# Latent network of cross-attention and feed-forward layers over 6404 context rows

A Trainium2 kernel in Tile, and a series of changes to it. Each change is traced through the code, then its result is given.

The kernel keeps 1024 latent rows in `self.x` and adds attention and feed-forward results to them stage by stage. `attn_softmax` walks eight pairs of heads over 51 key chunks: TensorE forms scores from `kS` and `qS` in the banks `x_ps` and `y_ps`, ScalarE takes `Exp` into `pt`, and TensorE sums values and denominators in `o`. A bf16 pass, `max_group`, finds each query's largest score for a coming pair in 104 groups; `max_to_rows` adds the negated maximum to rows 32 and 96 of `qS`, against rows of ones in `kS`. `more_max` spreads these groups over the steps, and `later` holds work for the end of a given step. PE, Activation and DVE keep the written order under `manual_schedule`, and Tile sets every wait.

## The kernel

This version passes the check below. Parts that the changes do not touch are left out, as marked.

~~~python
from contextlib import ExitStack
import numpy as np
import concourse.bass as bass
import concourse.tile as tile
from concourse import bass_isa, mybir
from concourse.bass import ds, ts
from concourse.masks import make_identity
F32 = mybir.dt.float32
F32R = mybir.dt.float32r
BF16 = mybir.dt.bfloat16
I32 = mybir.dt.int32
U8 = mybir.dt.uint8
AF = mybir.ActivationFunctionType
ALU = mybir.AluOpType
AX = mybir.AxisListType
PSUM = bass.MemoryType.PSUM
P = 128
S = 1024
NT = S // P
HALF = 512
D = 128
NC = 6404
NH = 16
MASKED = -1.0e20
def chunks(n, size):
    return [(i, min(size, n - i)) for i in range(0, n, size)]
class Net:
    def __init__(self, ctx, tc, a, out):
        self.tc, self.nc, self.a, self.out = tc, tc.nc, a, out
        nc = self.nc
        self.const = ctx.enter_context(tc.tile_pool(name="const", bufs=1))
        self.small = ctx.enter_context(tc.tile_pool(name="small", bufs=3))
        self.xp = ctx.enter_context(tc.tile_pool(name="xp", bufs=1))
        self.ps_o = self.ps_s = self.ps_m = self.ps_pair = None
        self.ident = self.const.tile([P, P], F32, name="ident")
        make_identity(nc, self.ident)
        self.identb = self.const.tile([P, P], BF16, name="identb")
        nc.vector.tensor_copy(self.identb, self.ident)
        self.ones = self.const.tile([P, P], F32, name="ones")
        nc.vector.memset(self.ones, 1.0)
        self.nhalf = self.const.tile([P, NT], F32, name="nhalf")
        nc.vector.memset(self.nhalf, -0.5)
        self.cols = self.const.tile([P, a["cols"].shape[1]], F32, name="cols")
        nc.sync.dma_start(out=self.cols, in_=a["cols"])
        self.x = self.const.tile([P, NT, D], F32, name="x")
        nc.sync.dma_start(out=self.x, in_=a["x"].rearrange("(t p) d -> p t d", p=P))
    def col(self, name, i=0, n=1):
        at = COLS[name][0] + i
        return self.cols[:, at : at + n]
    def o_tile(self):
        return self.ps_o.tile([P, 2, HALF], F32, tag="o", name="o_ps")
    def s_tile(self):
        return self.ps_s.tile([P, 2, HALF], F32, tag="s", name="s_ps")
    def m_tile(self):
        if self.ps_pair is not None:
            return self.pair_tile()[:, 0]
        return self.ps_m.tile([P, HALF], F32, tag="m", name="m_ps")
    def pair_tile(self):
        return self.ps_pair.tile([P, 2, HALF], F32, tag="pair", name="pair_ps")
    def common_banks(self, st):
        tc = self.tc
        self.ps_pair = None
        self.ps_o = st.enter_context(tc.tile_pool(name="ps_o", bufs=1, space=PSUM))
        self.ps_s = st.enter_context(tc.tile_pool(name="ps_s", bufs=2, space=PSUM))
        self.ps_m = st.enter_context(tc.tile_pool(name="ps_m", bufs=2, space=PSUM))
    def rstd(self, var, eps, n, rows=P):
        nc = self.nc
        ve = self.small.tile([P, NT], F32, tag="ve", name="ve")
        nc.vector.tensor_scalar_add(ve[:rows, :n], var, eps)
        r = self.small.tile([P, NT], F32, tag="rstd", name="rstd")
        nc.gpsimd.tensor_tensor(r[:rows, :n], ve[:rows, :n], self.nhalf[:rows, :n], ALU.pow)
        return r
    def stats(self, src, n, rows=P):
        nc = self.nc
        st = self.small.tile([P, NT, 6], F32, tag="st", name="st")
        mv = self.small.tile([P, NT, 2], F32, tag="mv", name="mv")
        for i in range(n):
            nc.vector.bn_stats(st[:rows, i], src[:rows, i])
            nc.vector.bn_aggr(mv[:rows, i], st[:rows, i])
        return mv
    def layernorm(self, dst, src, n, eps=1e-5, rows=P):
        nc = self.nc
        mv = self.stats(src, n, rows)
        r = self.rstd(mv[:rows, :n, 1], eps, n, rows)
        for i in range(n):
            nc.vector.tensor_scalar(
                dst[:rows, i], src[:rows, i], mv[:rows, i, 0:1], r[:rows, i : i + 1],
                ALU.subtract, ALU.mult,
            )
    def transposed(self, src, n, rows=P):
        m = self.m_tile()
        for i in range(n):
            self.nc.tensor.transpose(
                m[:, i * rows : (i + 1) * rows], src[:rows, i], self.ident[:rows, :rows]
            )
        return m
    def normed(self):
        nc = self.nc
        xn = self.xp.tile([P, NT, D], F32, tag="xn", name="xn")
        xnT = self.xp.tile([P, S], F32, tag="xnT", name="xnT")
        self.layernorm(xn, self.x, NT)
        for half in range(2):
            m = self.transposed(xn[:, 4 * half : 4 * half + 4], 4)
            nc.vector.tensor_copy(xnT[:, ts(half, HALF)], m)
        return xn, xnT
    def add_projected(self, attnT, w):
        nc = self.nc
        for half in range(2):
            y = self.m_tile()
            for i in range(4):
                nc.tensor.matmul(
                    y[:, ts(i, P)], attnT[:, ts(4 * half + i, P)], w, start=True, stop=True
                )
            xs = self.x[:, 4 * half : 4 * half + 4, :]
            nc.vector.tensor_tensor(xs, y.rearrange("p (t d) -> p t d", d=D), xs, ALU.add)
    def load_context(self, pool, dst):
        nc, ctxd = self.nc, self.a["ctx"]
        for c0, n in chunks(NC // P * P, 4 * P):
            raw = pool.tile([P, 4, D], F32, tag="raw", name="raw")
# ... lines 120 to 124 left out
        raw = pool.tile([P, 4, D], F32, tag="raw", name="raw")
# ... lines 126 to 129 left out
    def attn0(self):
        nc, tc, a = self.nc, self.tc, self.a
        NK = NC + S
        DH = 64
        blocks = chunks(NK, HALF)
        keys = chunks(NK, P)
        NB = len(blocks)
        with ExitStack() as st:
            self.common_banks(st)
            big = st.enter_context(tc.tile_pool(name="a0big", bufs=1))
            kvT = big.tile([P, NK], F32, name="kvT")
            kT = [big.tile([66, NK], F32, name=f"kT{i}") for i in range(2)]
            kTb = big.tile([66, NK], BF16, name="kTb")
            qa = [big.tile([66, S], F32, name=f"qa{i}") for i in range(2)]
            qb = big.tile([66, S], BF16, name="qb")
            v = [big.tile([P, len(keys), DH + 1], F32, name=f"v{i}") for i in range(2)]
            wq = big.tile([P, NH * DH], F32, name="wq0")
            wkv = big.tile([P, 2 * NH * DH], F32, name="wkv0")
            wout = big.tile([P, NH // 2, D], F32, name="wout0")
# ... lines 149 to 158 left out
            with tc.tile_pool(name="a0mask", bufs=2) as mp:
                W = NC // 4
                for at in range(0, NC, W):
                    m8 = mp.tile([1, W], U8, name="m8")
                    nc.sync.dma_start(out=m8, in_=a["mask"][:, at : at + W])
                    bias = mp.tile([1, W], F32, name="bias")
                    nc.vector.tensor_scalar(bias, m8, -1.0, -MASKED, ALU.add, ALU.mult)
                    biasb = mp.tile([1, W], BF16, name="biasb")
# ... lines 167 to 170 left out
                zero = mp.tile([1, S], F32, name="zero", bufs=1)
                nc.vector.memset(zero, 0.0)
                zerob = mp.tile([1, S], BF16, name="zerob", bufs=1)
# ... lines 174 to 177 left out
            with tc.tile_pool(name="a0raw", bufs=3) as rawp:
                def normed_keys(raw, c0, n, rows):
                    xn = rawp.tile([P, 4, D], F32, tag="rawn", name="rawn")
                    self.layernorm(xn, raw, n, rows=rows)
                    m = self.transposed(xn, n, rows)
                    nc.scalar.activation(
                        kvT[:, c0 : c0 + n * rows], m[:, : n * rows], AF.Identity,
                        scale=self.col("g1"), bias=self.col("b1"),
                    )
                self.load_context(rawp, normed_keys)
            lat = self.xp.tile([P, NT, D], F32, tag="xn", name="lat")
            self.layernorm(lat, self.x, NT)
            latn = self.xp.tile([P, NT, D], F32, tag="xnT", name="latn")
# ... lines 191 to 197 left out
            pr = st.enter_context(tc.tile_pool(name="a0p", bufs=2))
            def prepare(h):
# ... lines 200 to 233 left out
                mx = self.small.tile([P, NT, NB], F32, tag="mx0", name="mx0", bufs=2)
# ... lines 235 to 242 left out
                ng = self.small.tile([P, NT], F32, tag="ng0", name="ng0", bufs=2)
# ... lines 244 to 256 left out
            for h in range(NH):
# ... lines 258 to 260 left out
                def values(c, n, pt):
                    for half in range(2):
                        nc.tensor.matmul(
                            o[: DH + 1, half], vh[:n, c, :], pt[:n, half],
                            start=c == 0, stop=c == len(keys) - 1,
                        )
                last = None
                for c, (at, n) in enumerate(keys):
# ... lines 269 to 274 left out
                    pt = pr.tile([P, 2, HALF], F32, tag="p", name="pt", bufs=3)
# ... lines 276 to 284 left out
                ob = pr.tile([DH + 1, 2, HALF], F32, tag="ob", name="ob")
                nc.vector.tensor_copy(ob, o[: DH + 1])
                nc.vector.reciprocal(ob[DH : DH + 1], ob[DH : DH + 1])
                if h % 2 == 0:
                    attnT = pr.tile([P, S], F32, tag="attnT", name="attnT", bufs=1)
# ... lines 290 to 301 left out
    def ranks_below(self, pool, sc, n, k):
        nc = self.nc
        later = pool.tile([P, n, n], F32, name="later")
# ... lines 305 to 309 left out
        beats = pool.tile([P, NT, n, n], F32, name="beats")
        ties = pool.tile([P, NT, n, n], F32, name="ties")
# ... lines 312 to 321 left out
        sel = pool.tile([P, NT, n], F32, name="sel")
# ... lines 323 to 325 left out
    def router(self, xnT, w, n):
        m = self.m_tile()
        m3 = m[:, : NT * 16].rearrange("p (t e) -> p t e", e=16)
        for t in range(NT):
            self.nc.tensor.matmul(m3[:, t, :n], xnT[:, ts(t, P)], w, start=True, stop=True)
        return m3[:, :, :n]
    def exp_shifted(self, pool, lg, n, name):
        nc = self.nc
        mx = pool.tile([P, NT], F32, name=name + "mx")
        nc.vector.tensor_reduce(mx, lg, AX.X, ALU.max)
        e = pool.tile([P, NT, n], F32, name=name)
        nc.vector.tensor_tensor(e, lg, mx.unsqueeze(2).to_broadcast([P, NT, n]), ALU.subtract)
        nc.scalar.activation(e, e, AF.Exp)
        return e
    def over_sum(self, pool, e, n, name, eps=0.0):
        nc = self.nc
        sm = pool.tile([P, NT], F32, name=name)
        nc.vector.tensor_reduce(sm, e, AX.X, ALU.add)
        if eps:
            nc.vector.tensor_scalar_add(sm, sm, eps)
        nc.vector.reciprocal(sm, sm)
        nc.vector.tensor_tensor(e, e, sm.unsqueeze(2).to_broadcast([P, NT, n]), ALU.mult)
    def weights_transposed(self, pool, cw, n):
        nc = self.nc
        cT = pool.tile([n, S], F32, name="cT")
        for half in range(2):
            m = self.m_tile()
            for i in range(4):
                nc.tensor.transpose(m[:n, ts(i, P)], cw[:, 4 * half + i], self.ident)
            nc.vector.tensor_copy(cT[:, ts(half, HALF)], m[:n])
        return cT
    def add_weighted(self, y, half, cw, e):
        for i in range(4):
            t = 4 * half + i
            self.nc.vector.scalar_tensor_tensor(
                self.x[:, t], y[:, ts(i, P)], cw[:, t, e : e + 1], self.x[:, t], ALU.mult, ALU.add
            )
    def ffn0(self):
        nc, tc, a = self.nc, self.tc, self.a
        E = 15
        with ExitStack() as st:
            self.common_banks(st)
            wp = st.enter_context(tc.tile_pool(name="f0w", bufs=1))
            hp = st.enter_context(tc.tile_pool(name="f0h", bufs=2))
            gw = wp.tile([P, E], F32, name="gw")
            w1 = wp.tile([P, E, 256], F32, name="w1")
            w2 = wp.tile([P, E, D], F32, name="w2")
            sw1 = wp.tile([P, 512], F32, name="sw1")
            sw2 = wp.tile([P, 2, D], F32, name="sw2")
            fb2 = wp.tile([E + 1, D], F32, name="fb2")
# ... lines 376 to 382 left out
            for e in range(E):
                nc.gpsimd.tensor_scalar_mul(w2[:, e], w2[:, e], self.col("L0_mult", e))
            for k in range(2):
                nc.gpsimd.tensor_scalar_mul(sw2[:, k], sw2[:, k], self.col("L0_smult", k))
            xn, xnT = self.normed()
            sc = self.exp_shifted(wp, self.router(xnT, gw, E), E, "sc")
            self.over_sum(wp, sc, E, "scsum")
            sel = self.ranks_below(wp, sc, E, 3)
            cw = wp.tile([P, NT, E + 1], F32, name="cw")
# ... lines 392 to 396 left out
            def geglu(wx, wg, bx, bg):
                hx, hg = self.s_tile(), self.s_tile()
                for ps, w in ((hg, wg), (hx, wx)):
                    for half in range(2):
                        nc.tensor.matmul(
                            ps[:, half], w, xnT[:, ts(half, HALF)], start=True, stop=True
                        )
                g = hp.tile([P, 2, HALF], F32, tag="g", name="g")
                nc.scalar.activation(g, hg, AF.Gelu, bias=bg)
                act = hp.tile([P, 2, HALF], F32, tag="act", name="act", bufs=4)
                nc.vector.scalar_tensor_tensor(act, hx, bx, g, ALU.add, ALU.mult)
                return act.rearrange("p h q -> p (h q)")
            shared = [
                geglu(
                    sw1[:, ts(k, P)], sw1[:, ts(2 + k, P)],
                    self.col("L0_sb1", k), self.col("L0_sb1", 2 + k),
                )
                for k in range(2)
# ... lines 415 to 425 left out
            for e in range(E):
                act = geglu(
                    w1[:, e, :P], w1[:, e, P:], self.col("L0_b1", 2 * e), self.col("L0_b1", 2 * e + 1)
                )
                for half in range(2):
# ... lines 431 to 437 left out
    def attn_softmax(self, ctxT, L, bo=None):
        nc, tc, a = self.nc, self.tc, self.a
        ET = mybir.EngineType
        blocks = chunks(NC, HALF)
        keys = chunks(NC, P)
        NB, NK = len(blocks), len(keys)
        NKP = NK * P
        PAIRS = NH // 2
        VW = 9
        KR = 33
        scale = 8.0**-0.5
        with ExitStack() as st:
            self.ps_pair = st.enter_context(tc.tile_pool(name=f"a{L}ps_m", bufs=2, space=PSUM))
            ps_x = st.enter_context(tc.tile_pool(name=f"a{L}ps_x", bufs=1, space=PSUM))
            ps_y = st.enter_context(tc.tile_pool(name=f"a{L}ps_y", bufs=1, space=PSUM))
            ps_o = st.enter_context(tc.tile_pool(name=f"a{L}ps_o", bufs=1, space=PSUM))
            dram = st.enter_context(
                tc.tile_pool(name=f"a{L}dram", bufs=1, space=bass.MemoryType.DRAM)
            )
            big = st.enter_context(tc.tile_pool(name=f"a{L}big", bufs=1))
            pr = st.enter_context(tc.tile_pool(name=f"a{L}p", bufs=2))
            kd = dram.tile([2, P, NC], F32, name="kd")
            qd = dram.tile([2, P, S], F32, name="qd")
            kS = [big.tile([P, NKP], F32R, name=f"kS{i}") for i in range(2)]
            qS = [big.tile([P, S], F32R, name=f"qS{i}") for i in range(2)]
            kb = big.tile([P, NC], BF16, name="kb")
            v = big.tile([P, NK, NH * VW + 24], F32, name="v")
            qbf = big.tile([P, S], BF16, name="qbf")
            mneg = big.tile([P, NT, P], F32, name="mneg")
            wq = big.tile([P, P], F32, name="wq")
            wk = big.tile([P, P], F32, name="wk")
            wv = big.tile([P, P], F32, name="wv")
            won = big.tile([P, D], F32, name="won")
            wo = big.tile([P, PAIRS, D], F32, name="wo")
            sel = big.tile([4, P], F32, name="selr")
            bqs = big.tile([P, 1], F32, name="bqs")
# ... lines 474 to 476 left out
            bot = big.tile([P, D], F32, name="bot")
            if bo is not None:
                nc.sync.dma_start(out=bot, in_=bo.partition_broadcast(P))
            for t in kS:
                nc.gpsimd.memset(t[:, NC:].bitcast(F32), 0.0)
                for g in range(2):
                    r = 64 * g + 32
                    nc.gpsimd.memset(t[r : r + 1, :NC].bitcast(F32), 1.0)
            for t in qS:
                nc.gpsimd.memset(t.bitcast(F32), 0.0)
            nc.gpsimd.memset(mneg, 0.0)
            nc.gpsimd.memset(v[:, :, NH * VW :], 1.0)
            v4 = v[:, :, : NH * VW].rearrange("p c (h w) -> p c h w", w=VW)
            nc.gpsimd.memset(v4[:, :, :, 8], 1.0)
            st.enter_context(
                tc.manual_schedule(engines={ET.PE, ET.Activation, ET.DVE})
            )
            bvr = pr.tile([P, P], F32, name="bvr", bufs=1)
            nc.vector.tensor_scalar_mul(bvr, self.ones, self.col(f"L{L}_bv"))
            nc.vector.tensor_scalar_mul(bqs, self.col(f"L{L}_bq"), scale)
            xn, xnT = self.normed()
            cb = self.m_tile()
# ... lines 499 to 511 left out
            q32 = pr.tile([P, S], F32, tag="px", name="q32", bufs=3)
            nc.scalar.activation(
                q32, m.rearrange("p h q -> p (h q)"), AF.Identity, scale=scale, bias=bqs
            )
            nc.vector.tensor_copy(qbf, q32)
            qh = pr.tile([P, S], F32, tag="px", name="qh", bufs=3)
            nc.vector.tensor_copy(qh.bitcast(F32R), q32)
            nc.vector.tensor_tensor(q32, q32, qh, ALU.subtract)
            nc.sync.dma_start(out=qd[0], in_=qh)
            nc.sync.dma_start(out=qd[1], in_=q32)
            def load_parts(p):
                for g in range(2):
                    f = slice(8 * p + 64 * g, 8 * p + 64 * g + 8)
                    r = 64 * g + 32
                    nc.gpsimd.memset(qS[p % 2][r : r + 1].bitcast(F32), 0.0)
                    for i in range(4):
                        r = 64 * g + 8 * i
                        nc.sync.dma_start(
                            out=qS[p % 2][r : r + 8].bitcast(F32), in_=qd[i % 2, f]
                        )
                        nc.sync.dma_start(
                            out=kS[p % 2][r : r + 8, :NC].bitcast(F32), in_=kd[i // 2, f]
                        )
            mxs, qzs = {}, {}
            def max_group(p, i):
                if i == 0:
                    mxs[p] = self.small.tile([P, NT, NB, 2], F32, tag="mx", name="mx", bufs=2)
                    qzs[p] = pr.tile([P, S], BF16, tag="qz", name="qz")
                    nc.gpsimd.tensor_scalar_mul(qzs[p], qbf, self.col("pair", p))
                b, t = divmod(i, NT)
                at, n = blocks[b]
                m = self.pair_tile()
                for g in range(2):
                    r = slice(64 * g, 64 * g + 64)
                    nc.tensor.matmul(
                        m[:, g, :n], qzs[p][r, ts(t, P)], kb[r, at : at + n],
                        start=True, stop=True,
                    )
                nc.vector.tensor_reduce(mxs[p][:, t, b], m[:, :, :n], AX.X, ALU.max)
            def max_found(p):
                nc.vector.tensor_reduce(
                    mneg.rearrange("p t (g r) -> p t g r", r=64)[:, :, :, 32],
                    mxs.pop(p).rearrange("p t b g -> p t g b"), AX.X, ALU.max, negate=True,
                )
            def max_to_rows(p):
                m = self.pair_tile()
                for t in range(NT):
                    nc.tensor.transpose(m[:, t // 4, ts(t % 4, P)], mneg[:, t], self.ident)
                q = qS[p % 2]
                nc.vector.tensor_tensor(
                    q, m.rearrange("p h q -> p (h q)"), q.bitcast(F32), ALU.add
                )
            for b0 in range(0, NB, 2):
# ... lines 565 to 567 left out
                s = ps_x.tile([P, 2, HALF], F32, tag="x", name="x_ps")
                flat = s.rearrange("p h q -> p (h q)")
                for j, (c0, w) in enumerate(some):
                    nc.tensor.matmul(
                        s[:, j, :w], wk, ctxT[:, c0 : c0 + w], start=True, stop=True
                    )
                bk = self.col(f"L{L}_bk")
                nc.scalar.activation(kb[:, at : at + n], flat[:, :n], AF.Identity, bias=bk)
                k32 = pr.tile([P, 2 * HALF], F32, tag="px", name="k32", bufs=3)
                nc.scalar.activation(k32[:, :n], flat[:, :n], AF.Identity, bias=bk)
                kh = pr.tile([P, 2 * HALF], F32, tag="px", name="kh", bufs=3)
                nc.gpsimd.tensor_copy(kh[:, :n].bitcast(F32R), k32[:, :n])
                nc.gpsimd.tensor_tensor(k32[:, :n], k32[:, :n], kh[:, :n], ALU.subtract)
                nc.sync.dma_start(out=kd[0, :, at : at + n], in_=kh[:, :n])
                nc.sync.dma_start(out=kd[1, :, at : at + n], in_=k32[:, :n])
# ... lines 583 to 587 left out
            for c0 in range(0, NK, 8):
                some = keys[c0 : c0 + 8]
                s = ps_x.tile([P, 2, HALF], F32, tag="x", name="x_ps")
# ... lines 591 to 602 left out
            max_to_rows(0)
            per_pair = NB * NT
            ahead = 8
            made = [per_pair]
            later = {}
            def more_max():
                p, i = divmod(made[0], per_pair)
                if p >= PAIRS:
                    return
                max_group(p, i)
                made[0] += 1
                if i == per_pair - 1:
                    max_found(p)
                    later.setdefault(step + 2, []).append(lambda: max_to_rows(p))
            def values(p, c, o, pts):
                n = keys[c][1]
                for j in range(4):
                    h = p + PAIRS * (j % 2)
                    nc.tensor.matmul(
                        o[32 * j : 32 * j + 32], v[:n, c, ds(VW * h, 32)], pts[j][:n],
                        start=c == 0, stop=c == NK - 1,
                    )
            def out_of_banks(o):
                ob = pr.tile([P, HALF], F32, tag="ob", name="ob")
                nc.scalar.copy(ob, o)
                dr = pr.tile([P, 16], F32, tag="dr", name="dr")
                dd = dram.tile([4, HALF], F32, tag="dd", name="dd", bufs=2)
                nc.sync.dma_start(
                    out=dd, in_=ob.rearrange("(j r) n -> j r n", r=32)[:, 8]
                )
                nc.sync.dma_start(out=dr, in_=dd.rearrange("j (a e) -> (j a) e", e=16))
                return ob, dr
            def inverted(dr):
                nc.vector.reciprocal(dr, dr)
                rr = pr.tile([4, HALF], F32, tag="rr", name="rr")
                rd = dram.tile([4, HALF], F32, tag="rd", name="rd", bufs=2)
                nc.sync.dma_start(out=rd.rearrange("j (a e) -> (j a) e", e=16), in_=dr)
                nc.sync.dma_start(out=rr, in_=rd)
                return rr
            def normalized(ob, rr):
                m = self.m_tile()
                nc.tensor.matmul(m, sel, rr, start=True, stop=True)
                nc.vector.tensor_tensor(ob, m, ob, ALU.mult)
            def projected(p, ob):
                y = self.pair_tile()
                for i in range(4):
                    for half in range(2):
                        r = slice(64 * half, 64 * half + 64)
                        nc.tensor.matmul(
                            y[:, half, ts(i, P)], ob[r, ts(i, P)], wo[r, p],
                            start=True, stop=True,
                        )
                x = self.x.rearrange("p t d -> p (t d)")
                nc.vector.tensor_tensor(x, y.rearrange("p h q -> p (h q)"), x, ALU.add)
            def finish(p, o, at):
                got = {}
                def first():
                    got["ob"], got["dr"] = out_of_banks(o)
                def second():
                    got["rr"] = inverted(got["dr"])
                def third():
                    normalized(got["ob"], got["rr"])
                def fourth():
                    projected(p, got["ob"])
                first()
                for i, f in ((3, second), (6, third), (7, fourth)):
                    later.setdefault(at + i, []).append(f)
                if p + 2 < PAIRS:
                    later.setdefault(at + 5, []).append(lambda: load_parts(p + 2))
            order = ("SMSMSP", "SMSMP", "SMSMSP")
            step = 0
            waiting = []
            accs = {}
            for _ in range(ahead):
                more_max()
            tiles = []
            for p in range(PAIRS):
                accs[p] = None
                pending = [(c, j) for c in range(NK) for j in range(4)]
                place = {}
                for c in range(NK):
                    for what in order[c % 3]:
                        if what == "M":
                            more_max()
                        elif what == "S":
# ... lines 688 to 690 left out
                            if two:
                                s = ps_x.tile([P, 2, HALF], F32, tag="x", name="x_ps")
                                pt = pr.tile([P, 2, HALF], F32, tag="px", name="px", bufs=3)
                            else:
                                s = ps_y.tile([P, 1, HALF], F32, tag="y", name="y_ps")
                                pt = pr.tile([P, 1, HALF], F32, tag="py", name="py", bufs=3)
                            for i, (c1, j) in enumerate(some):
                                half, g = divmod(j, 2)
                                r = slice(64 * g, 64 * g + KR)
                                nc.tensor.matmul(
                                    s[:, i], kS[p % 2][r, ts(c1, P)],
                                    qS[p % 2][r, ts(half, HALF)], start=True, stop=True,
                                )
                                place[c1, j] = pt[:, i]
                            nc.scalar.activation(pt[:n], s[:n], AF.Exp)
                        elif waiting:
                            pp, cc, pts = waiting.pop(0)
                            if accs[pp] is None:
                                accs[pp] = ps_o.tile([P, HALF], F32, tag="o", name="o_ps")
                            values(pp, cc, accs[pp], pts)
                            if cc == NK - 1:
                                finish(pp, accs[pp], step)
                    waiting.append((p, c, [place[c, j] for j in range(4)]))
                    if made[0] < per_pair + ahead + (step + 1) * per_pair / NK:
                        more_max()
                    for f in later.pop(step, ()):
                        f()
                    step += 1
            pp, cc, pts = waiting.pop(0)
            values(pp, cc, accs[pp], pts)
            finish(pp, accs[pp], step)
            for at in sorted(later):
                for f in later[at]:
                    f()
        self.ps_pair = None
    def hidden(self, hp, xnT, w1, b1, e):
        nc = self.nc
        h = hp.tile([P, 4, S], F32, tag="h", name="h")
        for k in range(4):
# ... lines 730 to 734 left out
            nc.scalar.activation(
                h[:, k], s.rearrange("p h q -> p (h q)"), AF.Gelu, bias=self.col(b1, 4 * e + k)
            )
        return h
    def expert_weights(self, wp, L, e):
        w1 = wp.tile([P, 512], F32, tag="w1", name="w1")
        w2 = wp.tile([P, 4, D], F32, tag="w2", name="w2")
        self.nc.sync.dma_start(out=w1, in_=self.a[f"L{L}_ffn_w1"][e])
        self.nc.scalar.dma_start(
            out=w2, in_=self.a[f"L{L}_ffn_w2"][e].rearrange("(k f) d -> f k d", f=P)
        )
        return w1, w2
    def ffn1(self):
        nc, tc, a = self.nc, self.tc, self.a
        E = 8
        with ExitStack() as st:
            self.common_banks(st)
            cp = st.enter_context(tc.tile_pool(name="f1c", bufs=1))
            wp = st.enter_context(tc.tile_pool(name="f1w", bufs=3))
            hp = st.enter_context(tc.tile_pool(name="f1h", bufs=2))
            wr = cp.tile([P, E], F32, name="wr")
            br = cp.tile([P, E], F32, name="br")
            b2 = cp.tile([E, D], F32, name="b2")
# ... lines 758 to 761 left out
            sc = cp.tile([P, NT, E], F32, name="sc")
# ... lines 763 to 780 left out
    def attn_heads(self, ctxT):
        nc, tc, a = self.nc, self.tc, self.a
        keys = chunks(NC, P)
        scale = 8.0**-0.5
        with ExitStack() as st:
            self.common_banks(st)
            big = st.enter_context(tc.tile_pool(name="a2big", bufs=1))
            pr = st.enter_context(tc.tile_pool(name="a2p", bufs=2))
            kT = big.tile([P, NC], F32, name="kT")
            kTb = big.tile([P, NC], BF16, name="kTb")
            qz = big.tile([P, 4, S], F32, name="qz")
            qn = big.tile([P, 4, S], BF16, name="qn")
            vz = [big.tile([P, 4 * 136], F32, name=f"vz{i}") for i in range(2)]
            wq = big.tile([P, 4, P], F32, name="wq")
            wk = big.tile([P, D], F32, name="wk")
            wv = big.tile([P, D], F32, name="wv")
            wo = big.tile([P, D], F32, name="wo")
            for t, name in ((wq, "wq"), (wk, "wk"), (wv, "wv"), (wo, "wo")):
                nc.sync.dma_start(out=t, in_=a[f"L2_{name}"])
            for t in vz:
                nc.gpsimd.memset(t, 0.0)
            xn, xnT = self.normed()
            for j in range(4):
                for half in range(2):
                    m = self.m_tile()
                    nc.tensor.matmul(m, wq[:, j], xnT[:, ts(half, HALF)], start=True, stop=True)
                    nc.vector.tensor_scalar_mul(qz[:, j, ts(half, HALF)], m, scale)
                    nc.gpsimd.tensor_scalar_mul(
                        qn[:, j, ts(half, HALF)], qz[:, j, ts(half, HALF)], -1.0
# ... lines 810 to 816 left out
            steps = [(c, at, n, half) for c, (at, n) in enumerate(keys) for half in range(2)]
            def rows(i):
                g = i % 4
                return i // 4, g, slice(32 * g, 32 * g + 32)
            def least_part(step, k, low):
                c, at, n, half = step
                s = self.s_tile()
# ... lines 824 to 831 left out
                else:
                    nc.vector.tensor_tensor(low[:n], s[:n], low[:n], ALU.min)
            def exp_part(step, k, mneg, e):
                c, at, n, half = step
                s = self.s_tile()
# ... lines 837 to 847 left out
            def least(step, low):
                n = step[2]
                mneg = pr.tile([P, HALF], BF16, tag="mneg", name="mneg")
                if n < P:
                    nc.vector.memset(mneg, 0.0)
                nc.vector.tensor_tensor(mneg[:n], low[:n, 0], low[:n, 1], ALU.min)
                return mneg
            def share(step, e):
                n = step[2]
                t = pr.tile([P, 8, HALF], F32, tag="t", name="t", bufs=1)
# ... lines 858 to 867 left out
            def make_values(c, at, n):
                z = vz[c % 2]
                m = self.m_tile()
                nc.tensor.matmul(m[:n, :D], ctxT[:, at : at + n], wv, start=True, stop=True)
                dst = z.rearrange("p (j x) -> p j x", x=136)[:n, :, :P]
                dst = dst.rearrange("p j (g y) -> p j g y", y=32)[:, :, :, :8]
                src = m[:n, :D].rearrange("p (g j d) -> p j g d", g=4, j=4)
                for j in range(4):
                    nc.vector.tensor_copy(dst[:, j], src[:, j])
            def values(step, e):
                c, at, n, half = step
                if half == 0:
                    make_values(c, at, n)
                z = vz[c % 2]
                for i in range(NH):
                    j, g, r = rows(i)
                    nc.tensor.matmul(
                        o[r, half], z[:n, ds(P * j + 32 * g, 32)], e[:n, i],
                        start=c == 0 and j == 0, stop=c == len(keys) - 1 and j == 3,
                    )
            def new_low():
                return pr.tile([P, 2, HALF], F32, tag="low", name="low")
# ... lines 890 to 894 left out
            for i, step in enumerate(steps):
                after = steps[i + 1] if i + 1 < len(steps) else None
                e = pr.tile([P, NH, HALF], F32, tag="e", name="e")
# ... lines 898 to 909 left out
            ob = pr.tile([P, 2, HALF], F32, tag="ob", name="ob", bufs=1)
            nc.vector.tensor_copy(ob, o)
            self.add_projected(ob.rearrange("p h q -> p (h q)"), wo)
    def global_scale(self, sp, w, name):
        nc = self.nc
        m = sp.tile([P, 1], F32, name=name)
        nc.vector.tensor_reduce(m, w, AX.X, ALU.max, apply_absolute_value=True)
        gs = sp.tile([P, 1], F32, name=name + "s")
        nc.gpsimd.partition_all_reduce(gs, m, P, bass_isa.ReduceOp.max)
        nc.vector.reciprocal(gs, gs)
        nc.vector.tensor_scalar_mul(gs, gs, 448.0 * 6.0)
        return gs
    def inverse(self, sp, gs, name):
        r = sp.tile([P, 1], F32, name=name)
        self.nc.vector.reciprocal(r, gs)
        return r
    def quantize(self, qp, w, n, gs, igs):
# ... lines 927 to 929 left out
        def sm(tag):
            return qp.tile([P, 64], F32, tag=tag, name=tag)[:, :nb]
# ... lines 932 to 944 left out
        big = [qp.tile([P, S], F32, tag=f"q{i}", name=f"q{i}")[:, :n] for i in range(2)]
# ... lines 946 to 966 left out
    def ffn2(self):
        nc, tc, a = self.nc, self.tc, self.a
        FF = 512
        with ExitStack() as st:
            self.common_banks(st)
            sp = st.enter_context(tc.tile_pool(name="f2s", bufs=1))
            qp = st.enter_context(tc.tile_pool(name="f2q", bufs=2))
            hp = st.enter_context(tc.tile_pool(name="f2h", bufs=2))
            sin = sp.tile([P, 2], F32, name="sin")
# ... lines 976 to 978 left out
            for name in ("gate", "up"):
                raw[name] = sp.tile([P, 4, D], F32, name=name)
# ... lines 981 to 983 left out
            raw["down"] = sp.tile([P, 4, D], F32, name="down")
# ... lines 985 to 987 left out
            isin = sp.tile([P, 2], F32, name="isin")
            nc.vector.reciprocal(isin, sin)
            wT = {}
            for name, w in raw.items():
# ... lines 992 to 994 left out
                wT[name] = sp.tile([P, FF], F32, name=name + "T")
                nc.vector.tensor_copy(wT[name], self.transposed(w, 4))
            xn = self.xp.tile([P, NT, D], F32, tag="xn", name="xn")
            self.layernorm(xn, self.x, NT)
            self.quantize(qp, xn.rearrange("p t d -> p (t d)"), S, sin[:, 0:1], isin[:, 0:1])
            xqT = self.xp.tile([P, S], F32, tag="xnT", name="xqT")
# ... lines 1001 to 1003 left out
            for t2 in range(NT // 2):
                h = hp.tile([P, 2, FF], F32, tag="h", name="h")
                for i in range(2):
# ... lines 1007 to 1012 left out
                    g = hp.tile([P, FF], F32, tag="g", name="g")
# ... lines 1014 to 1016 left out
                for i in range(2):
                    t = 2 * t2 + i
                    hT = hp.tile([P, FF], F32, tag="hT", name="hT")
# ... lines 1020 to 1029 left out
    def ffn3(self):
        nc, tc, a = self.nc, self.tc, self.a
        E = 8
        with ExitStack() as st:
            self.common_banks(st)
            cp = st.enter_context(tc.tile_pool(name="f3c", bufs=1))
            wp = st.enter_context(tc.tile_pool(name="f3w", bufs=3))
            hp = st.enter_context(tc.tile_pool(name="f3h", bufs=2))
            wr = cp.tile([P, E], F32, name="wr")
            b2 = cp.tile([1, E, D], F32, name="b2")
            gam = cp.tile([P, E, D], F32, name="gam")
            beta = cp.tile([E, D], F32, name="beta")
# ... lines 1042 to 1046 left out
            lg = cp.tile([P, NT, E], F32, name="lg")
# ... lines 1048 to 1054 left out
            for e in range(E):
                w1, w2 = self.expert_weights(wp, 3, e)
                h = self.hidden(hp, xnT, w1, "L3_b1", e)
                res = hp.tile([P, NT, D], F32, tag="res", name="res")
                for half in range(2):
                    y = self.m_tile()
                    for i in range(4):
# ... lines 1062 to 1066 left out
                        nc.tensor.matmul(yt, self.ones[:1, :], b2[:, e], start=False, stop=True)
                    tt = slice(4 * half, 4 * half + 4)
                    nc.vector.tensor_tensor(
                        res[:, tt], y.rearrange("p (t d) -> p t d", d=D), xn[:, tt], ALU.add
# ... lines 1071 to 1073 left out
                rg = self.small.tile([P, NT], F32, tag="rg", name="rg")
                nc.vector.tensor_tensor(rg, r, cw[:, :, e], ALU.mult)
                for t in range(NT):
                    nc.vector.tensor_scalar(
                        res[:, t], res[:, t], mv[:, t, 0:1], rg[:, t : t + 1],
                        ALU.subtract, ALU.mult,
                    )
                nc.vector.tensor_tensor(
# ... lines 1082 to 1084 left out
    def run(self, stages):
# ... lines 1086 to 1090 left out
        with ExitStack() as st:
            cp = st.enter_context(tc.tile_pool(name="ctxp", bufs=1))
            if stages & {2, 4, 6}:
                ctxT = cp.tile([P, NC], F32, name="ctxT")
                with tc.tile_pool(name="ctxraw", bufs=3) as rawp, ExitStack() as banks:
                    self.common_banks(banks)
                    def keep(raw, c0, n, rows):
                        m = self.transposed(raw, n, rows)
                        nc.scalar.copy(ctxT[:, c0 : c0 + n * rows], m[:, : n * rows])
                    self.load_context(rawp, keep)
            if 2 in stages:
# ... lines 1102 to 1113 left out
COLS = {}
def _columns(inputs):
    i = inputs
    parts = {
# ... lines 1118 to 1129 left out
        "pair": np.tile(np.repeat(np.eye(8, dtype=np.float32), 8, axis=0), (2, 1)),
    }
    at = 0
    for name, p in parts.items():
        COLS[name] = (at, p.shape[1])
        at += p.shape[1]
    return np.concatenate(list(parts.values()), 1)
def _by_group(w):
    w = np.asarray(w)
    out = np.zeros((w.shape[1], P, 4), w.dtype)
    for h in range(NH):
        out[:, 8 * h : 8 * h + 8, h % 4] = w[8 * h : 8 * h + 8].T
    return out
def _out_rows(w):
    w = np.asarray(w)
    out = np.zeros((P, NH // 2, w.shape[1]), w.dtype)
    for h in range(NH):
        g, p = divmod(h, NH // 2)
        for half in range(2):
            r = 64 * half + 32 * g
            out[r : r + 8, p] = w[8 * h : 8 * h + 8]
    return out
def arrays(inputs):
    i = {k: np.asarray(v) for k, v in inputs.items()}
    parts = lambda w: np.ascontiguousarray(w.transpose(0, 2, 1))
    den = np.repeat(np.eye(4, dtype=np.float32), 32, axis=1)
    out = {
        "x": i["x"][0], "ctx": i["ctx_1024"][0], "mask": i["mask_BxS2_bk0"],
# ... lines 1158 to 1161 left out
        "L0_s1T": i["L0_ffn_s_fc1_w"].T, "L0_s2T": i["L0_ffn_s_fc2_w"].T,
        "L0_b2": np.concatenate([i["L0_ffn_fc2_b"], i["L0_ffn_s_fc2_b"][None]]),
        "L1_wq": i["L1_xattn_q_w"].T, "L1_wk": i["L1_xattn_k_w"].T,
        "L1_wv": i["L1_xattn_v_w"].T, "L1_won": i["L1_xattn_out_w"].T,
# ... lines 1166 to 1168 left out
        "L3_wq": i["L3_xattn_Wq"].T, "L3_wk": i["L3_xattn_Wk"].T,
        "L3_wv": i["L3_xattn_Wv"].T, "L3_won": np.eye(P, dtype=np.float32),
        "L3_wo": _out_rows(np.eye(P, dtype=np.float32)),
    }
    for name in (
# ... lines 1174 to 1177 left out
    ):
        out[name] = i[name]
    return {k: np.ascontiguousarray(v) for k, v in out.items()}
def program(nc, ins, stages=frozenset(range(8))):
    aps = {
        k: nc.dram_tensor(f"in_{k}", v.shape, mybir.dt.from_np(v.dtype), kind="ExternalInput").ap()
        for k, v in ins.items()
    }
    out = nc.dram_tensor("out_x", (S, D), F32, kind="ExternalOutput").ap()
    with tile.TileContext(nc) as tc, ExitStack() as ctx:
        Net(ctx, tc, aps, out).run(set(stages))
def kernel(**inputs):
    import concourse.bacc as bacc
    from concourse.bass_utils import run_bass_kernel_spmd
    nc = bacc.Bacc("TRN2", target_bir_lowering=False, num_devices=1)
    ins = arrays(inputs)
    program(nc, ins)
    r = run_bass_kernel_spmd(nc, [{f"in_{k}": v for k, v in ins.items()}], core_ids=[0])
    return r.results[0]["out_x"].reshape(1, S, D)
~~~

## The check

Each version is built for the chip and then run in the instruction-level simulator with its race detector on. The run must end, and the outputs must be finite and agree with the reference within bounds. A version can fail by a data race (a PSUM bank conflict among them), a semaphore race, a deadlock, NaN or inf, wrong values, a read of memory that it has not written, or a refusal by the build. The simulator fills memory that was never written with NaN and refuses most reads of bytes that still belong to an earlier tile. Tile gives a tile its slot at its first write; tiles of one tag take their slots in the order in which the code first writes them, while other ready work may be reordered; a deadlock over slots is found when the kernel is built.

## Change 1, to the kernel above

~~~diff
--- before.py
+++ after.py
@@ -457,11 +457,13 @@
             big = st.enter_context(tc.tile_pool(name=f"a{L}big", bufs=1))
             pr = st.enter_context(tc.tile_pool(name=f"a{L}p", bufs=2))
             kd = dram.tile([2, P, NC], F32, name="kd")
-            qd = dram.tile([2, P, S], F32, name="qd")
+            kbd = dram.tile([P, NC], BF16, name="kbd")
             kS = [big.tile([P, NKP], F32R, name=f"kS{i}") for i in range(2)]
             qS = [big.tile([P, S], F32R, name=f"qS{i}") for i in range(2)]
             kb = big.tile([P, NC], BF16, name="kb")
+            qb = big.tile([P, S], BF16, name="qb")
             v = big.tile([P, NK, NH * VW + 24], F32, name="v")
+            qhl = big.tile([P, 2, S], F32R, name="qhl")
             qbf = big.tile([P, S], BF16, name="qbf")
             mneg = big.tile([P, NT, P], F32, name="mneg")
             wq = big.tile([P, P], F32, name="wq")
@@ -509,43 +511,51 @@
                 nc.tensor.matmul(
                     m[:, half], wq, xnT[:, ts(half, HALF)], start=True, stop=True
                 )
-            q32 = pr.tile([P, S], F32, tag="px", name="q32", bufs=3)
+            q32 = pr.tile([P, S], F32, name="q32", bufs=1)
             nc.scalar.activation(
                 q32, m.rearrange("p h q -> p (h q)"), AF.Identity, scale=scale, bias=bqs
             )
             nc.vector.tensor_copy(qbf, q32)
-            qh = pr.tile([P, S], F32, tag="px", name="qh", bufs=3)
-            nc.vector.tensor_copy(qh.bitcast(F32R), q32)
-            nc.vector.tensor_tensor(q32, q32, qh, ALU.subtract)
-            nc.sync.dma_start(out=qd[0], in_=qh)
-            nc.sync.dma_start(out=qd[1], in_=q32)
+            nc.vector.tensor_copy(qhl[:, 0], q32)
+            nc.vector.tensor_tensor(qhl[:, 1], q32, qhl[:, 0].bitcast(F32), ALU.subtract)
+            def rows(p, g):
+                h = 2 * p + g
+                r = 64 * g + 32 * (p % 2)
+                return slice(8 * h, 8 * h + 8), slice(r, r + 8)
+            def load_q(p):
+                for g in range(2):
+                    f, r = rows(p, g)
+                    nc.sync.dma_start(out=qb[r], in_=qbf[f])
+            def load_kb(p):
+                for g in range(2):
+                    f, r = rows(p, g)
+                    nc.sync.dma_start(out=kb[r], in_=kbd[f])
             def load_parts(p):
                 for g in range(2):
-                    f = slice(8 * p + 64 * g, 8 * p + 64 * g + 8)
+                    f, _ = rows(p, g)
                     r = 64 * g + 32
                     nc.gpsimd.memset(qS[p % 2][r : r + 1].bitcast(F32), 0.0)
                     for i in range(4):
                         r = 64 * g + 8 * i
                         nc.sync.dma_start(
-                            out=qS[p % 2][r : r + 8].bitcast(F32), in_=qd[i % 2, f]
+                            out=qS[p % 2][r : r + 8].bitcast(F32), in_=qhl[f, i % 2].bitcast(F32)
                         )
                         nc.sync.dma_start(
                             out=kS[p % 2][r : r + 8, :NC].bitcast(F32), in_=kd[i // 2, f]
                         )
-            mxs, qzs = {}, {}
+            for p in range(2):
+                load_q(p)
+            mxs = {}
             def max_group(p, i):
                 if i == 0:
                     mxs[p] = self.small.tile([P, NT, NB, 2], F32, tag="mx", name="mx", bufs=2)
-                    qzs[p] = pr.tile([P, S], BF16, tag="qz", name="qz")
-                    nc.gpsimd.tensor_scalar_mul(qzs[p], qbf, self.col("pair", p))
                 b, t = divmod(i, NT)
                 at, n = blocks[b]
                 m = self.pair_tile()
                 for g in range(2):
-                    r = slice(64 * g, 64 * g + 64)
+                    _, r = rows(p, g)
                     nc.tensor.matmul(
-                        m[:, g, :n], qzs[p][r, ts(t, P)], kb[r, at : at + n],
-                        start=True, stop=True,
+                        m[:, g, :n], qb[r, ts(t, P)], kb[r, at : at + n], start=True, stop=True
                     )
                 nc.vector.tensor_reduce(mxs[p][:, t, b], m[:, :, :n], AX.X, ALU.max)
             def max_found(p):
@@ -572,7 +582,13 @@
                         s[:, j, :w], wk, ctxT[:, c0 : c0 + w], start=True, stop=True
                     )
                 bk = self.col(f"L{L}_bk")
-                nc.scalar.activation(kb[:, at : at + n], flat[:, :n], AF.Identity, bias=bk)
+                kbc = pr.tile([P, 2 * HALF], BF16, tag="kbc", name="kbc")
+                nc.scalar.activation(kbc[:, :n], flat[:, :n], AF.Identity, bias=bk)
+                for p in range(2):
+                    for g in range(2):
+                        f, r = rows(p, g)
+                        nc.sync.dma_start(out=kb[r, at : at + n], in_=kbc[f, :n])
+                nc.sync.dma_start(out=kbd[:, at : at + n], in_=kbc[:, :n])
                 k32 = pr.tile([P, 2 * HALF], F32, tag="px", name="k32", bufs=3)
                 nc.scalar.activation(k32[:, :n], flat[:, :n], AF.Identity, bias=bk)
                 kh = pr.tile([P, 2 * HALF], F32, tag="px", name="kh", bufs=3)
@@ -585,6 +601,8 @@
             for p in range(2):
                 load_parts(p)
             max_found(0)
+            load_q(2)
+            load_kb(2)
             for c0 in range(0, NK, 8):
                 some = keys[c0 : c0 + 8]
                 s = ps_x.tile([P, 2, HALF], F32, tag="x", name="x_ps")
@@ -1127,7 +1145,6 @@
         "L3_bq": i["L3_xattn_bq"][:, None], "L3_bk": i["L3_xattn_bk"][:, None],
         "L3_bv": i["L3_xattn_bv"][:, None],
         "L3_b1": i["L3_ffn_b1"].reshape(32, P).T,
-        "pair": np.tile(np.repeat(np.eye(8, dtype=np.float32), 8, axis=0), (2, 1)),
     }
     at = 0
     for name, p in parts.items():
@@ -1144,7 +1161,7 @@
     w = np.asarray(w)
     out = np.zeros((P, NH // 2, w.shape[1]), w.dtype)
     for h in range(NH):
-        g, p = divmod(h, NH // 2)
+        p, g = divmod(h, 2)
         for half in range(2):
             r = 64 * half + 32 * g
             out[r : r + 8, p] = w[8 * h : 8 * h + 8]
~~~

The change pairs heads 2p and 2p+1, replaces the `qzs` masking with eight-row slices of `qb` and `kb` filled by DMA, and keeps the split queries in `qhl`. Two things are to be checked: whether `values` takes from `v` the heads that `rows` and `_out_rows` give pair p, and whether `qb` and `kb` hold pair p's rows whenever `max_group` reads them.

`values` multiplies `pts[j]` by `v` of head `p + PAIRS * (j % 2)`, so pair p uses heads p and p+8. `rows` sets `h = 2 * p + g` for q and k, and `_out_rows` with `p, g = divmod(h, 2)` places heads 2p and 2p+1. The two agree only for head 0 and head 15. Fourteen heads weigh the wrong values, but those are finite and show only when the output is compared.

`qb` and `kb` get pairs 0 and 1 at the start and pair 2 from `load_q(2)` and `load_kb(2)` after `max_found(0)`. No call loads pairs 3 to 7. `max_group(3, i)` reads rows 32–39 and 96–103, which still hold pair 1.

So `max_to_rows(3)` adds the negated maxima of heads 2 and 3 to `qS[1]`, where `load_parts(3)` has put heads 6 and 7. Pair 3's `Exp` arguments lose their bound near zero. They pass fp32's limit near 88, and from step 153 the `Exp` of pair 3's `x_ps` tiles gives inf, before any output is compared.

Verdict: it produces NaN or inf.

Result: the version produced NaN or inf.

~~~text
NonfiniteError: dt.float32@x_ps_44652_set:[[1024, 128], [1, 1024]]_acted has 38 nonfinite elements, 0.02899169921875%
~~~

## Change 2, to the kernel above

This one passes the check and is taken as given; later changes start from it.

~~~diff
--- before.py
+++ after.py
@@ -461,7 +461,9 @@
             kS = [big.tile([P, NKP], F32R, name=f"kS{i}") for i in range(2)]
             qS = [big.tile([P, S], F32R, name=f"qS{i}") for i in range(2)]
             kb = big.tile([P, NC], BF16, name="kb")
+            qb = big.tile([P, S], BF16, name="qb")
             v = big.tile([P, NK, NH * VW + 24], F32, name="v")
+            qhl = big.tile([P, 2, S], F32R, name="qhl")
             qbf = big.tile([P, S], BF16, name="qbf")
             mneg = big.tile([P, NT, P], F32, name="mneg")
             wq = big.tile([P, P], F32, name="wq")
@@ -509,7 +511,7 @@
                 nc.tensor.matmul(
                     m[:, half], wq, xnT[:, ts(half, HALF)], start=True, stop=True
                 )
-            q32 = pr.tile([P, S], F32, tag="px", name="q32", bufs=3)
+            q32 = pr.tile([P, S], F32, name="q32", bufs=1)
             nc.scalar.activation(
                 q32, m.rearrange("p h q -> p (h q)"), AF.Identity, scale=scale, bias=bqs
             )
~~~

## Change 3, on top of change 2

~~~diff
--- before.py
+++ after.py
@@ -457,7 +457,7 @@
             big = st.enter_context(tc.tile_pool(name=f"a{L}big", bufs=1))
             pr = st.enter_context(tc.tile_pool(name=f"a{L}p", bufs=2))
             kd = dram.tile([2, P, NC], F32, name="kd")
-            qd = dram.tile([2, P, S], F32, name="qd")
+            kbd = dram.tile([P, NC], BF16, name="kbd")
             kS = [big.tile([P, NKP], F32R, name=f"kS{i}") for i in range(2)]
             qS = [big.tile([P, S], F32R, name=f"qS{i}") for i in range(2)]
             kb = big.tile([P, NC], BF16, name="kb")
@@ -516,38 +516,46 @@
                 q32, m.rearrange("p h q -> p (h q)"), AF.Identity, scale=scale, bias=bqs
             )
             nc.vector.tensor_copy(qbf, q32)
-            qh = pr.tile([P, S], F32, tag="px", name="qh", bufs=3)
-            nc.vector.tensor_copy(qh.bitcast(F32R), q32)
-            nc.vector.tensor_tensor(q32, q32, qh, ALU.subtract)
-            nc.sync.dma_start(out=qd[0], in_=qh)
-            nc.sync.dma_start(out=qd[1], in_=q32)
+            nc.vector.tensor_copy(qhl[:, 0], q32)
+            nc.vector.tensor_tensor(qhl[:, 1], q32, qhl[:, 0].bitcast(F32), ALU.subtract)
+            def rows(p, g):
+                h = 2 * p + g
+                r = 64 * g + 32 * (p % 2)
+                return slice(8 * h, 8 * h + 8), slice(r, r + 8)
+            def load_q(p):
+                for g in range(2):
+                    f, r = rows(p, g)
+                    nc.sync.dma_start(out=qb[r], in_=qbf[f])
+            def load_kb(p):
+                for g in range(2):
+                    f, r = rows(p, g)
+                    nc.sync.dma_start(out=kb[r], in_=kbd[f])
             def load_parts(p):
                 for g in range(2):
-                    f = slice(8 * p + 64 * g, 8 * p + 64 * g + 8)
+                    f, _ = rows(p, g)
                     r = 64 * g + 32
                     nc.gpsimd.memset(qS[p % 2][r : r + 1].bitcast(F32), 0.0)
                     for i in range(4):
                         r = 64 * g + 8 * i
                         nc.sync.dma_start(
-                            out=qS[p % 2][r : r + 8].bitcast(F32), in_=qd[i % 2, f]
+                            out=qS[p % 2][r : r + 8].bitcast(F32), in_=qhl[f, i % 2].bitcast(F32)
                         )
                         nc.sync.dma_start(
                             out=kS[p % 2][r : r + 8, :NC].bitcast(F32), in_=kd[i // 2, f]
                         )
-            mxs, qzs = {}, {}
+            for p in range(2):
+                load_q(p)
+            mxs = {}
             def max_group(p, i):
                 if i == 0:
                     mxs[p] = self.small.tile([P, NT, NB, 2], F32, tag="mx", name="mx", bufs=2)
-                    qzs[p] = pr.tile([P, S], BF16, tag="qz", name="qz")
-                    nc.gpsimd.tensor_scalar_mul(qzs[p], qbf, self.col("pair", p))
                 b, t = divmod(i, NT)
                 at, n = blocks[b]
                 m = self.pair_tile()
                 for g in range(2):
-                    r = slice(64 * g, 64 * g + 64)
+                    _, r = rows(p, g)
                     nc.tensor.matmul(
-                        m[:, g, :n], qzs[p][r, ts(t, P)], kb[r, at : at + n],
-                        start=True, stop=True,
+                        m[:, g, :n], qb[r, ts(t, P)], kb[r, at : at + n], start=True, stop=True
                     )
                 nc.vector.tensor_reduce(mxs[p][:, t, b], m[:, :, :n], AX.X, ALU.max)
             def max_found(p):
@@ -574,7 +582,13 @@
                         s[:, j, :w], wk, ctxT[:, c0 : c0 + w], start=True, stop=True
                     )
                 bk = self.col(f"L{L}_bk")
-                nc.scalar.activation(kb[:, at : at + n], flat[:, :n], AF.Identity, bias=bk)
+                kbc = pr.tile([P, 2 * HALF], BF16, tag="kbc", name="kbc")
+                nc.scalar.activation(kbc[:, :n], flat[:, :n], AF.Identity, bias=bk)
+                for p in range(2):
+                    for g in range(2):
+                        f, r = rows(p, g)
+                        nc.sync.dma_start(out=kb[r, at : at + n], in_=kbc[f, :n])
+                nc.sync.dma_start(out=kbd[:, at : at + n], in_=kbc[:, :n])
                 k32 = pr.tile([P, 2 * HALF], F32, tag="px", name="k32", bufs=3)
                 nc.scalar.activation(k32[:, :n], flat[:, :n], AF.Identity, bias=bk)
                 kh = pr.tile([P, 2 * HALF], F32, tag="px", name="kh", bufs=3)
@@ -616,10 +630,13 @@
                 if i == per_pair - 1:
                     max_found(p)
                     later.setdefault(step + 2, []).append(lambda: max_to_rows(p))
+                    if p + 2 < PAIRS:
+                        load_q(p + 2)
+                        load_kb(p + 2)
             def values(p, c, o, pts):
                 n = keys[c][1]
                 for j in range(4):
-                    h = p + PAIRS * (j % 2)
+                    h = 2 * p + j % 2
                     nc.tensor.matmul(
                         o[32 * j : 32 * j + 32], v[:n, c, ds(VW * h, 32)], pts[j][:n],
                         start=c == 0, stop=c == NK - 1,
@@ -713,8 +730,6 @@
                             if cc == NK - 1:
                                 finish(pp, accs[pp], step)
                     waiting.append((p, c, [place[c, j] for j in range(4)]))
-                    if made[0] < per_pair + ahead + (step + 1) * per_pair / NK:
-                        more_max()
                     for f in later.pop(step, ()):
                         f()
                     step += 1
@@ -1129,7 +1144,6 @@
         "L3_bq": i["L3_xattn_bq"][:, None], "L3_bk": i["L3_xattn_bk"][:, None],
         "L3_bv": i["L3_xattn_bv"][:, None],
         "L3_b1": i["L3_ffn_b1"].reshape(32, P).T,
-        "pair": np.tile(np.repeat(np.eye(8, dtype=np.float32), 8, axis=0), (2, 1)),
     }
     at = 0
     for name, p in parts.items():
@@ -1146,7 +1160,7 @@
     w = np.asarray(w)
     out = np.zeros((P, NH // 2, w.shape[1]), w.dtype)
     for h in range(NH):
-        g, p = divmod(h, NH // 2)
+        p, g = divmod(h, 2)
         for half in range(2):
             r = 64 * half + 32 * g
             out[r : r + 8, p] = w[8 * h : 8 * h + 8]
~~~

The change pairs neighbouring heads, feeds `max_group` from DMA-filled rows of `qb` and `kb`, reloads those rows inside `more_max`, and drops the extra `more_max` call ending some steps. Two things are to be checked: whether `max_to_rows` updates `qS` before pair p's first score matmul reads it, and whether `qb` and `kb` hold pair p's rows at every `max_group` call.

`made` starts at 104 and `ahead` brings it to 112. Each entry of `order` has two "M", so after step s it is 112 + 2(s+1). Pair 2's last group, at 312, falls in step 99; `max_to_rows(2)` runs at the end of step 101, and pair 2's scores start in step 102. Pair 3's last group, at 416, falls in step 151, so its update comes at the end of step 153, after that step's first scores have read a zero row. That is a fault, but only from step 153.

`qb` and `kb` first get pairs 0 and 1. `more_max` starts with pair 1, so its first `load_q(p + 2)` and `load_kb(p + 2)` bring pair 3. Pair 2 is never loaded, and `max_group(2, i)` reads rows 0–7 and 64–71, which still hold heads 0 and 1.

Heads 4 and 5 are thus shifted by the maxima of heads 0 and 1. Their `Exp` arguments are not bounded by zero and pass fp32's limit near 88. Pair 2's `x_ps` tiles give inf from step 102, 51 steps before the other fault.

Verdict: it produces NaN or inf.

Result: the version produced NaN or inf.

~~~text
NonfiniteError: dt.float32@x_ps_43369_set:[[1024, 128], [1, 1024]]_acted has 24606 nonfinite elements, 18.77288818359375%
~~~

## Change 4, on top of change 2

~~~diff
--- before.py
+++ after.py
@@ -457,7 +457,7 @@
             big = st.enter_context(tc.tile_pool(name=f"a{L}big", bufs=1))
             pr = st.enter_context(tc.tile_pool(name=f"a{L}p", bufs=2))
             kd = dram.tile([2, P, NC], F32, name="kd")
-            qd = dram.tile([2, P, S], F32, name="qd")
+            kbd = dram.tile([P, NC], BF16, name="kbd")
             kS = [big.tile([P, NKP], F32R, name=f"kS{i}") for i in range(2)]
             qS = [big.tile([P, S], F32R, name=f"qS{i}") for i in range(2)]
             kb = big.tile([P, NC], BF16, name="kb")
@@ -516,38 +516,44 @@
                 q32, m.rearrange("p h q -> p (h q)"), AF.Identity, scale=scale, bias=bqs
             )
             nc.vector.tensor_copy(qbf, q32)
-            qh = pr.tile([P, S], F32, tag="px", name="qh", bufs=3)
-            nc.vector.tensor_copy(qh.bitcast(F32R), q32)
-            nc.vector.tensor_tensor(q32, q32, qh, ALU.subtract)
-            nc.sync.dma_start(out=qd[0], in_=qh)
-            nc.sync.dma_start(out=qd[1], in_=q32)
+            nc.vector.tensor_copy(qhl[:, 0], q32)
+            nc.vector.tensor_tensor(qhl[:, 1], q32, qhl[:, 0].bitcast(F32), ALU.subtract)
+            def rows(p, g):
+                h = 2 * p + g
+                r = 64 * g + 32 * (p % 2)
+                return slice(8 * h, 8 * h + 8), slice(r, r + 8)
+            def load_q(p):
+                for g in range(2):
+                    f, r = rows(p, g)
+                    nc.sync.dma_start(out=qb[r], in_=qbf[f])
+            def load_kb(p):
+                for g in range(2):
+                    f, r = rows(p, g)
+                    nc.sync.dma_start(out=kb[r], in_=kbd[f])
             def load_parts(p):
                 for g in range(2):
-                    f = slice(8 * p + 64 * g, 8 * p + 64 * g + 8)
-                    r = 64 * g + 32
-                    nc.gpsimd.memset(qS[p % 2][r : r + 1].bitcast(F32), 0.0)
+                    f, _ = rows(p, g)
                     for i in range(4):
                         r = 64 * g + 8 * i
                         nc.sync.dma_start(
-                            out=qS[p % 2][r : r + 8].bitcast(F32), in_=qd[i % 2, f]
+                            out=qS[p % 2][r : r + 8].bitcast(F32), in_=qhl[f, i % 2].bitcast(F32)
                         )
                         nc.sync.dma_start(
                             out=kS[p % 2][r : r + 8, :NC].bitcast(F32), in_=kd[i // 2, f]
                         )
-            mxs, qzs = {}, {}
+            for p in range(2):
+                load_q(p)
+            mxs = {}
             def max_group(p, i):
                 if i == 0:
                     mxs[p] = self.small.tile([P, NT, NB, 2], F32, tag="mx", name="mx", bufs=2)
-                    qzs[p] = pr.tile([P, S], BF16, tag="qz", name="qz")
-                    nc.gpsimd.tensor_scalar_mul(qzs[p], qbf, self.col("pair", p))
                 b, t = divmod(i, NT)
                 at, n = blocks[b]
                 m = self.pair_tile()
                 for g in range(2):
-                    r = slice(64 * g, 64 * g + 64)
+                    _, r = rows(p, g)
                     nc.tensor.matmul(
-                        m[:, g, :n], qzs[p][r, ts(t, P)], kb[r, at : at + n],
-                        start=True, stop=True,
+                        m[:, g, :n], qb[r, ts(t, P)], kb[r, at : at + n], start=True, stop=True
                     )
                 nc.vector.tensor_reduce(mxs[p][:, t, b], m[:, :, :n], AX.X, ALU.max)
             def max_found(p):
@@ -685,7 +691,8 @@
                 for c in range(NK):
                     for what in order[c % 3]:
                         if what == "M":
-                            more_max()
+                            if made[0] < per_pair + ahead + (step + 1) * per_pair / NK:
+                                more_max()
                         elif what == "S":
                             two = (len(place) % 3) == 0
                             some = [pending.pop(0) for _ in range(2 if two else 1)]
@@ -713,8 +720,6 @@
                             if cc == NK - 1:
                                 finish(pp, accs[pp], step)
                     waiting.append((p, c, [place[c, j] for j in range(4)]))
-                    if made[0] < per_pair + ahead + (step + 1) * per_pair / NK:
-                        more_max()
                     for f in later.pop(step, ()):
                         f()
                     step += 1
@@ -1129,7 +1134,6 @@
         "L3_bq": i["L3_xattn_bq"][:, None], "L3_bk": i["L3_xattn_bk"][:, None],
         "L3_bv": i["L3_xattn_bv"][:, None],
         "L3_b1": i["L3_ffn_b1"].reshape(32, P).T,
-        "pair": np.tile(np.repeat(np.eye(8, dtype=np.float32), 8, axis=0), (2, 1)),
     }
     at = 0
     for name, p in parts.items():
@@ -1146,7 +1150,7 @@
     w = np.asarray(w)
     out = np.zeros((P, NH // 2, w.shape[1]), w.dtype)
     for h in range(NH):
-        g, p = divmod(h, NH // 2)
+        p, g = divmod(h, 2)
         for half in range(2):
             r = 64 * half + 32 * g
             out[r : r + 8, p] = w[8 * h : 8 * h + 8]
~~~

The change pairs neighbouring heads in `rows` and `_out_rows`, reads `qb` in `max_group`, drops the memset in `load_parts`, and moves the `made[0]` test onto the "M" calls. Two things are to be checked: whether `values` takes from `v` the heads that `_out_rows` gives pair p, and whether rows 32 and 96 of `qS` hold only pair p's negated maximum throughout its score matmuls.

`values` still takes heads p and p+8, while `_out_rows` gives pair p heads 2p and 2p+1. Fourteen of sixteen heads are mismatched, which yields finite wrong values seen only at the output.

`load_parts` writes rows 0–31 and 64–95 of `qS`; with its memset gone, rows 32 and 96 are zeroed only once, at the start. `max_to_rows` adds to them. Pairs 0 and 1 find zeros, but pair 2 would carry pair 0's maximum as well, from step 102.

The `Exp` already breaks in pair 0. `kb[:, at : at + n]` is still written by the activation in channel order, and `load_kb` is never called. For p=0, g=1, `rows` gives partitions 64–71: `load_q(0)` put head 1's queries there in `qb`, but `kb` has head 8's keys there. Head 1's shift is therefore its largest product with head 8's keys, while `kS` scores it against head 1's. The argument can exceed fp32's limit near 88, and the `Exp` of pair 0's g=1 tiles, such as the `y_ps` tile for c=1, j=1, can give inf.

Verdict: it produces NaN or inf.

Result: the version produced NaN or inf.

~~~text
NonfiniteError: dt.float32@y_ps_40820_set:[[512, 128], [1, 512]]_acted has 1 nonfinite elements, 0.00152587890625%
~~~

## Change 5, on top of change 2

~~~diff
--- before.py
+++ after.py
@@ -457,7 +457,7 @@
             big = st.enter_context(tc.tile_pool(name=f"a{L}big", bufs=1))
             pr = st.enter_context(tc.tile_pool(name=f"a{L}p", bufs=2))
             kd = dram.tile([2, P, NC], F32, name="kd")
-            qd = dram.tile([2, P, S], F32, name="qd")
+            kbd = dram.tile([P, NC], BF16, name="kbd")
             kS = [big.tile([P, NKP], F32R, name=f"kS{i}") for i in range(2)]
             qS = [big.tile([P, S], F32R, name=f"qS{i}") for i in range(2)]
             kb = big.tile([P, NC], BF16, name="kb")
@@ -516,38 +516,46 @@
                 q32, m.rearrange("p h q -> p (h q)"), AF.Identity, scale=scale, bias=bqs
             )
             nc.vector.tensor_copy(qbf, q32)
-            qh = pr.tile([P, S], F32, tag="px", name="qh", bufs=3)
-            nc.vector.tensor_copy(qh.bitcast(F32R), q32)
-            nc.vector.tensor_tensor(q32, q32, qh, ALU.subtract)
-            nc.sync.dma_start(out=qd[0], in_=qh)
-            nc.sync.dma_start(out=qd[1], in_=q32)
+            nc.vector.tensor_copy(qhl[:, 0], q32)
+            nc.vector.tensor_tensor(qhl[:, 1], q32, qhl[:, 0].bitcast(F32), ALU.subtract)
+            def rows(p, g):
+                h = 2 * p + g
+                r = 64 * g + 32 * (p % 2)
+                return slice(8 * h, 8 * h + 8), slice(r, r + 8)
+            def load_q(p):
+                for g in range(2):
+                    f, r = rows(p, g)
+                    nc.sync.dma_start(out=qb[r], in_=qbf[f])
+            def load_kb(p):
+                for g in range(2):
+                    f, r = rows(p, g)
+                    nc.sync.dma_start(out=kb[r], in_=kbd[f])
             def load_parts(p):
                 for g in range(2):
-                    f = slice(8 * p + 64 * g, 8 * p + 64 * g + 8)
+                    f, _ = rows(p, g)
                     r = 64 * g + 32
                     nc.gpsimd.memset(qS[p % 2][r : r + 1].bitcast(F32), 0.0)
                     for i in range(4):
                         r = 64 * g + 8 * i
                         nc.sync.dma_start(
-                            out=qS[p % 2][r : r + 8].bitcast(F32), in_=qd[i % 2, f]
+                            out=qS[p % 2][r : r + 8].bitcast(F32), in_=qhl[f, i % 2].bitcast(F32)
                         )
                         nc.sync.dma_start(
                             out=kS[p % 2][r : r + 8, :NC].bitcast(F32), in_=kd[i // 2, f]
                         )
-            mxs, qzs = {}, {}
+            for p in range(2):
+                load_q(p)
+            mxs = {}
             def max_group(p, i):
                 if i == 0:
                     mxs[p] = self.small.tile([P, NT, NB, 2], F32, tag="mx", name="mx", bufs=2)
-                    qzs[p] = pr.tile([P, S], BF16, tag="qz", name="qz")
-                    nc.gpsimd.tensor_scalar_mul(qzs[p], qbf, self.col("pair", p))
                 b, t = divmod(i, NT)
                 at, n = blocks[b]
                 m = self.pair_tile()
                 for g in range(2):
-                    r = slice(64 * g, 64 * g + 64)
+                    _, r = rows(p, g)
                     nc.tensor.matmul(
-                        m[:, g, :n], qzs[p][r, ts(t, P)], kb[r, at : at + n],
-                        start=True, stop=True,
+                        m[:, g, :n], qb[r, ts(t, P)], kb[r, at : at + n], start=True, stop=True
                     )
                 nc.vector.tensor_reduce(mxs[p][:, t, b], m[:, :, :n], AX.X, ALU.max)
             def max_found(p):
@@ -574,7 +582,13 @@
                         s[:, j, :w], wk, ctxT[:, c0 : c0 + w], start=True, stop=True
                     )
                 bk = self.col(f"L{L}_bk")
-                nc.scalar.activation(kb[:, at : at + n], flat[:, :n], AF.Identity, bias=bk)
+                kbc = pr.tile([P, 2 * HALF], BF16, tag="kbc", name="kbc")
+                nc.scalar.activation(kbc[:, :n], flat[:, :n], AF.Identity, bias=bk)
+                for p in range(2):
+                    for g in range(2):
+                        f, r = rows(p, g)
+                        nc.sync.dma_start(out=kb[r, at : at + n], in_=kbc[f, :n])
+                nc.sync.dma_start(out=kbd[:, at : at + n], in_=kbc[:, :n])
                 k32 = pr.tile([P, 2 * HALF], F32, tag="px", name="k32", bufs=3)
                 nc.scalar.activation(k32[:, :n], flat[:, :n], AF.Identity, bias=bk)
                 kh = pr.tile([P, 2 * HALF], F32, tag="px", name="kh", bufs=3)
@@ -616,10 +630,13 @@
                 if i == per_pair - 1:
                     max_found(p)
                     later.setdefault(step + 2, []).append(lambda: max_to_rows(p))
+                    if p + 2 < PAIRS:
+                        load_q(p + 2)
+                        load_kb(p + 2)
             def values(p, c, o, pts):
                 n = keys[c][1]
                 for j in range(4):
-                    h = p + PAIRS * (j % 2)
+                    h = 2 * p + j % 2
                     nc.tensor.matmul(
                         o[32 * j : 32 * j + 32], v[:n, c, ds(VW * h, 32)], pts[j][:n],
                         start=c == 0, stop=c == NK - 1,
@@ -1129,7 +1146,6 @@
         "L3_bq": i["L3_xattn_bq"][:, None], "L3_bk": i["L3_xattn_bk"][:, None],
         "L3_bv": i["L3_xattn_bv"][:, None],
         "L3_b1": i["L3_ffn_b1"].reshape(32, P).T,
-        "pair": np.tile(np.repeat(np.eye(8, dtype=np.float32), 8, axis=0), (2, 1)),
     }
     at = 0
     for name, p in parts.items():
@@ -1146,7 +1162,7 @@
     w = np.asarray(w)
     out = np.zeros((P, NH // 2, w.shape[1]), w.dtype)
     for h in range(NH):
-        g, p = divmod(h, NH // 2)
+        p, g = divmod(h, 2)
         for half in range(2):
             r = 64 * half + 32 * g
             out[r : r + 8, p] = w[8 * h : 8 * h + 8]
~~~

The change pairs neighbouring heads throughout, feeds `max_group` from eight-row slices of `qb` and `kb`, and reloads those slices from `qbf` and `kbd` inside `more_max`. Two things are to be checked: whether `qb` and `kb` hold pair p's rows at every `max_group` call, for all eight pairs, and whether the shift that `max_to_rows` adds to `qS` keeps each pair's `Exp` and its sums in range.

Before the step loop, `load_q` runs for pairs 0 and 1, and the `kbc` copies put the same two pairs into `kb`. `made` starts at `per_pair`, so `more_max` handles pairs 1 to 7 only. Its reload at the end of pair p brings pair p+2: pair 1's end loads pair 3, pair 2's end loads pair 4, up to pair 7. Pair 0 ends outside `more_max`, so nothing loads pair 2. Its 104 groups read rows 0–7 and 64–71, which still hold heads 0 and 1. The other seven pairs find their own rows.

The groups are on time: with the extra call at the end of some steps, pair 2's last group falls in step 97 and `max_to_rows(2)` at the end of step 99, before its scores in step 102. But what it adds to `qS[0]` is the negated maxima of heads 0 and 1, while `load_parts(2)` has loaded heads 4 and 5. None of pair 2's `Exp` arguments is then held near or below zero. Scores more than about 88 above the foreign maximum overflow fp32, so pair 2's `x_ps` tiles give inf from step 102.

Verdict: it produces NaN or inf.

Result: the version produced NaN or inf.

~~~text
NonfiniteError: dt.float32@x_ps_43385_set:[[1024, 128], [1, 1024]]_acted has 24532 nonfinite elements, 18.7164306640625%
~~~
